# Reordered kernel tail: the seventh slot's final layernorm moves from VectorE to ScalarE, stores are re-sequenced, and TensorE gets filler matmuls

A Trainium2 kernel in raw Bass, reviewed for correctness before it was run.

## The reference

~~~python
import numpy as np
import jax
import jax.numpy as jnp
def _softmax(x, axis=-1):
    return jax.nn.softmax(x, axis=axis)
def _gelu(x):
    return jax.nn.gelu(x, approximate=True)
def _silu(x):
    return jax.nn.silu(x)
def _sigmoid(x):
    return jax.nn.sigmoid(x)
def _layernorm(x, axis=-1, eps=1e-05):
    m = jnp.mean(x, axis=axis, keepdims=True)
    v = jnp.var(x, axis=axis, keepdims=True)
    return (x - m) / jnp.sqrt(v + eps)
def _scatter_add(tgt, idx, src, axis=0):
    return tgt.at[idx].add(src)
def _segment_sum(src, seg, n):
    return jax.ops.segment_sum(src, seg, n)
kernel_name = 'mk_adj_resnorm_d4_adj_r2_0cf339'
def setup_inputs(seed: int=0):
    np.random.seed(seed)
    _w = jnp.asarray
    def _rec_inputs():
        import jax
        import jax.numpy as jnp
        _gk = jax.random.key(seed)
        x = -0.0003929 + 0.9999 * jax.random.normal(jax.random.fold_in(_gk, 1), (32, 256, 128), jnp.float32)
        _a = jax.random.bernoulli(jax.random.fold_in(_gk, 2), 0.0078125, (256, 256))
        _a = jnp.logical_or(_a, jnp.swapaxes(_a, -1, -2))
        _a = jnp.logical_or(_a, jnp.eye(256, dtype=bool))
        _af = _a.astype(jnp.float32)
        _af = _af * jax.random.uniform(jax.random.fold_in(_gk, 3), (256, 256), jnp.float32, 0.05, 1)
        adj = _af
        return (x, adj)
    x, adj = _rec_inputs()
    def _L0_gnn_setup():
        import jax, jax.numpy as jnp
        import numpy as np
        EPS = 1e-05
        def _batchnorm(x, gamma, beta):
            mu = jnp.mean(x, axis=0)
            var = jnp.var(x, axis=0)
            return (x - mu) * jax.lax.rsqrt(var + EPS) * gamma + beta
        key = jax.random.key(seed)
        ks = jax.random.split(key, 4)
        b, n, d, h, o = (32, 1024, 128, 256, 128)
        features = jax.random.normal(ks[0], (b, n, d), dtype=jnp.float32)
        A = jax.random.uniform(ks[1], (n, n), dtype=jnp.float32)
        lim1 = float(np.sqrt(6.0 / (d + h)))
        W1 = jax.random.uniform(ks[2], (h, d), minval=-lim1, maxval=lim1, dtype=jnp.float32)
        b1 = jnp.zeros((h,), jnp.float32)
        lim2 = float(np.sqrt(6.0 / (h + o)))
        W2 = jax.random.uniform(ks[3], (o, h), minval=-lim2, maxval=lim2, dtype=jnp.float32)
        b2 = jnp.zeros((o,), jnp.float32)
        g1 = jnp.ones((h,), jnp.float32)
        be1 = jnp.zeros((h,), jnp.float32)
        g2 = jnp.ones((o,), jnp.float32)
        be2 = jnp.zeros((o,), jnp.float32)
        return {'features': features, 'A': A, 'W1': W1, 'b1': b1, 'g1': g1, 'be1': be1, 'W2': W2, 'b2': b2, 'g2': g2, 'be2': be2}
    _L0_gnn_all = _L0_gnn_setup()
    _L0_gnn_in = {k: v for k, v in _L0_gnn_all.items() if k in ('W1', 'b1', 'g1', 'be1', 'W2', 'b2', 'g2', 'be2')}
    del _L0_gnn_all
    def _L1_gnn_setup():
        import jax, jax.numpy as jnp
        import numpy as np
        BT, N, D, HEADS, E = (512, 64, 128, 4, 256)
        LRELU_SLOPE = 0.2
        EPS = 1e-08
        key = jax.random.key(seed)
        ks = jax.random.split(key, 8)
        d = D
        return {'H': jax.random.normal(ks[0], (BT, N, d), jnp.float32), 'W_lin': jax.random.normal(ks[1], (d, d), jnp.float32) / np.sqrt(d).astype(np.float32), 'W_val': jax.random.normal(ks[2], (d, d), jnp.float32) / np.sqrt(d).astype(np.float32), 'a': jax.random.normal(ks[3], (HEADS, d // HEADS), jnp.float32), 'W_out': jax.random.normal(ks[4], (d, d), jnp.float32) / np.sqrt(d).astype(np.float32), 'A0': jax.random.uniform(ks[5], (N, N), jnp.float32), 'src': jax.random.randint(ks[6], (E,), 0, N, jnp.int32), 'dst': jax.random.randint(ks[7], (E,), 0, N, jnp.int32)}
    _L1_gnn_all = _L1_gnn_setup()
    _L1_gnn_in = {k: v for k, v in _L1_gnn_all.items() if k in ('W_lin', 'W_val', 'a', 'W_out', 'src', 'dst')}
    del _L1_gnn_all
    def _L2_gnn_setup():
        import jax, jax.numpy as jnp
        import numpy as np
        N = 2048
        NFEAT, NHID, NCLASS = (128, 256, 128)
        B = 4
        def _slconv(x, adj, S, W):
            support = jnp.einsum('bnf,fh->bnh', x, W)
            weighting = adj * S
            return jnp.einsum('nm,bmh->bnh', weighting, support)
        key = jax.random.key(seed)
        ks = jax.random.split(key, 6)
        x = jax.random.normal(ks[0], (B, N, NFEAT), dtype=jnp.float32)
        adj = jax.random.uniform(ks[1], (N, N), dtype=jnp.float32)
        S = jnp.ones((N, N), dtype=jnp.float32)
        W1 = jax.random.normal(ks[2], (NFEAT, NHID), dtype=jnp.float32) / np.sqrt(NFEAT)
        W2 = jax.random.normal(ks[3], (NHID, 2 * NHID), dtype=jnp.float32) / np.sqrt(NHID)
        W3 = jax.random.normal(ks[4], (2 * NHID, NCLASS), dtype=jnp.float32) / np.sqrt(2 * NHID)
        return {'x': x, 'adj': adj, 'S': S, 'W1': W1, 'W2': W2, 'W3': W3}
    _L2_gnn_all = _L2_gnn_setup()
    _L2_gnn_in = {k: v for k, v in _L2_gnn_all.items() if k in ('W1', 'W2', 'W3')}
    del _L2_gnn_all
    def _L3_gnn_setup():
        import jax, jax.numpy as jnp
        import numpy as np
        ALPHA = 0.2
        key = jax.random.key(seed)
        k1, k2, k3, k4 = jax.random.split(key, 4)
        B, N, Fin, Fout = (8, 1024, 128, 128)
        h = jax.random.normal(k1, (B, N, Fin), dtype=jnp.float32)
        adj = jax.random.randint(k2, (N, N), 0, 2).astype(jnp.float32)
        adj = jnp.maximum(adj, jnp.eye(N, dtype=jnp.float32))
        def xavier(k, shape, gain=1.414):
            fan_in, fan_out = (shape[0], shape[1])
            a = gain * np.sqrt(6.0 / (fan_in + fan_out))
            return jax.random.uniform(k, shape, dtype=jnp.float32, minval=-a, maxval=a)
        W = xavier(k3, (Fin, Fout))
        a = xavier(k4, (2 * Fout, 1))
        return {'h': h, 'adj_matrix': adj, 'W': W, 'a': a}
    _L3_gnn_all = _L3_gnn_setup()
    _L3_gnn_in = {k: v for k, v in _L3_gnn_all.items() if k in ('W', 'a')}
    del _L3_gnn_all
    return {'x': x, 'adj': adj, 'L0_gnn_W1': _L0_gnn_in['W1'], 'L0_gnn_b1': _L0_gnn_in['b1'], 'L0_gnn_g1': _L0_gnn_in['g1'], 'L0_gnn_be1': _L0_gnn_in['be1'], 'L0_gnn_W2': _L0_gnn_in['W2'], 'L0_gnn_b2': _L0_gnn_in['b2'], 'L0_gnn_g2': _L0_gnn_in['g2'], 'L0_gnn_be2': _L0_gnn_in['be2'], 'L1_gnn_W_lin': _L1_gnn_in['W_lin'], 'L1_gnn_W_val': _L1_gnn_in['W_val'], 'L1_gnn_a': _L1_gnn_in['a'], 'L1_gnn_W_out': _L1_gnn_in['W_out'], 'L1_gnn_src': _L1_gnn_in['src'], 'L1_gnn_dst': _L1_gnn_in['dst'], 'L2_gnn_W1': _L2_gnn_in['W1'], 'L2_gnn_W2': _L2_gnn_in['W2'], 'L2_gnn_W3': _L2_gnn_in['W3'], 'L3_gnn_W': _L3_gnn_in['W'], 'L3_gnn_a': _L3_gnn_in['a']}
def reference(x, adj, L0_gnn_W1, L0_gnn_b1, L0_gnn_g1, L0_gnn_be1, L0_gnn_W2, L0_gnn_b2, L0_gnn_g2, L0_gnn_be2, L1_gnn_W_lin, L1_gnn_W_val, L1_gnn_a, L1_gnn_W_out, L1_gnn_src, L1_gnn_dst, L2_gnn_W1, L2_gnn_W2, L2_gnn_W3, L3_gnn_W, L3_gnn_a):
    import jax
    import jax.numpy as jnp
    def _L0_gnn_ref(features, A, W1, b1, g1, be1, W2, b2, g2, be2):
        import jax, jax.numpy as jnp
        import numpy as np
        EPS = 1e-05
        def _batchnorm(x, gamma, beta):
            mu = jnp.mean(x, axis=0)
            var = jnp.var(x, axis=0)
            return (x - mu) * jax.lax.rsqrt(var + EPS) * gamma + beta
        b, n, d = features.shape
        A_norm = A + jnp.eye(n, dtype=A.dtype)
        deg = jnp.sum(A_norm, axis=0) + jnp.sum(A_norm, axis=1) - jnp.diagonal(A_norm)
        dinv = jax.lax.rsqrt(deg)
        A_hat = A_norm * dinv[:, None] * dinv[None, :]
        agg = jnp.einsum('nm,bmd->bnd', A_hat, features)
        x = agg.reshape(-1, d)
        h = jax.nn.relu(_batchnorm(x @ W1.T + b1, g1, be1))
        out = h @ W2.T + b2
        out = _batchnorm(out, g2, be2)
        return out.reshape(b, n, -1)
    def _L1_gnn_ref(H, W_lin, W_val, a, W_out, A0, src, dst):
        import jax, jax.numpy as jnp
        import numpy as np
        BT, N, D, HEADS, E = (512, 64, 128, 4, 256)
        LRELU_SLOPE = 0.2
        EPS = 1e-08
        bt, n, d = H.shape
        h, dh = a.shape
        Xq = (H @ W_lin.T).reshape(bt, n, h, dh)
        Xv = (H @ W_val.T).reshape(bt, n, h, dh)
        Qs = Xq[:, src]
        Kt = Xq[:, dst]
        e = jnp.einsum('behd,hd->beh', jax.nn.leaky_relu(Qs + Kt, LRELU_SLOPE), a)
        e = e + jnp.log(A0[src, dst] + EPS)[None, :, None]
        e_t = e.transpose(1, 0, 2)
        m = jax.ops.segment_max(e_t, src, num_segments=n)
        ex = jnp.exp(e_t - m[src])
        denom = jax.ops.segment_sum(ex, src, num_segments=n)
        attn = ex / denom[src]
        Vt = Xv[:, dst].transpose(1, 0, 2, 3)
        Y = jax.ops.segment_sum(attn[..., None] * Vt, src, num_segments=n)
        Y = Y.transpose(1, 0, 2, 3).reshape(bt, n, d)
        return Y @ W_out.T
    def _L2_gnn_ref(x, adj, S, W1, W2, W3):
        import jax, jax.numpy as jnp
        import numpy as np
        N = 2048
        NFEAT, NHID, NCLASS = (128, 256, 128)
        B = 4
        def _slconv(x, adj, S, W):
            support = jnp.einsum('bnf,fh->bnh', x, W)
            weighting = adj * S
            return jnp.einsum('nm,bmh->bnh', weighting, support)
        h = jax.nn.relu(_slconv(x, adj, S, W1))
        h = jax.nn.relu(_slconv(h, adj, S, W2))
        return _slconv(h, adj, S, W3)
    def _L3_gnn_ref(h, adj_matrix, W, a):
        import jax, jax.numpy as jnp
        import numpy as np
        ALPHA = 0.2
        Fout = W.shape[1]
        Wh = jnp.einsum('bnf,fo->bno', h, W)
        a1, a2 = (a[:Fout, 0], a[Fout:, 0])
        s1 = Wh @ a1
        s2 = Wh @ a2
        e = s1[:, :, None] + s2[:, None, :]
        e = jnp.where(e >= 0, e, ALPHA * e)
        e = jnp.where(adj_matrix[None] == 0, -jnp.inf, e)
        attention = jax.nn.softmax(e, axis=-1)
        h_prime = jnp.einsum('bij,bjo->bio', attention, Wh)
        return h_prime
    x = _layernorm(x + _L0_gnn_ref(x, adj, L0_gnn_W1, L0_gnn_b1, L0_gnn_g1, L0_gnn_be1, L0_gnn_W2, L0_gnn_b2, L0_gnn_g2, L0_gnn_be2), axis=-1)
    x = _layernorm(x + _L1_gnn_ref(x, L1_gnn_W_lin, L1_gnn_W_val, L1_gnn_a, L1_gnn_W_out, adj, L1_gnn_src, L1_gnn_dst), axis=-1)
    x = _layernorm(x + _L2_gnn_ref(x, adj, adj, L2_gnn_W1, L2_gnn_W2, L2_gnn_W3), axis=-1)
    x = _layernorm(x + _L3_gnn_ref(x, adj, L3_gnn_W, L3_gnn_a), axis=-1)
    return x
_drawn_inputs = setup_inputs
def setup_inputs(seed=0):
    import zlib
    import numpy as np
    out = dict(_drawn_inputs(seed))
    spreads = {'L0_gnn_b1': (0.0, 0.1),
     'L0_gnn_g1': (1.0, 0.2),
     'L0_gnn_be1': (0.0, 0.1),
     'L0_gnn_b2': (0.0, 0.1),
     'L0_gnn_g2': (1.0, 0.2),
     'L0_gnn_be2': (0.0, 0.1)}
    factors = {}
    for name, (base, spread) in spreads.items():
        noise = np.random.default_rng([zlib.crc32(name.encode()), seed]).standard_normal(out[name].shape)
        drawn = base * np.exp(spread * noise) if base else spread * noise
        out[name] = jnp.asarray(drawn.astype(out[name].dtype))
    for name, factor in factors.items():
        out[name] = (out[name] * factor).astype(out[name].dtype)
    return out
~~~

## The kernel before

This version passed the check below.

Parts that the change does not touch are left out, as marked.

~~~python
from contextlib import ExitStack
import concourse.bass as bass
from concourse import mybir
F32 = mybir.dt.float32
F32R = mybir.dt.float32r
I32 = mybir.dt.int32
ALU = mybir.AluOpType
ACT = mybir.ActivationFunctionType
AX_X = mybir.AxisListType.X
P = 128
B, N, D = 32, 256, 128
T = N // P
E = 256
ET = E // P
HEADS = 4
DH = D // HEADS
H0 = 256
H2A, H2B = 256, 512
GA, GB = H2A // P, H2B // P
Q = B // 2
IT = Q // 2
W = 2 * N
BN_EPS = 1e-5
LN_EPS = 1e-5
LOG_EPS = 1e-8
SLOPE = 0.2
BIG = 1e30
def build(nc, x, adj, adj_t, w1_t, w2_t, bn_cols, wv_t, wq_t, a_head, wo_t, src,
          dst, edge_cols, l2w1, l2w2, l2w3, l3w, l3a, l3w_t, out):
    ctx = ExitStack()
    with ctx:
        def sb(name, shape, dt=F32, scope=ctx):
            return scope.enter_context(nc.sbuf_tensor(name, shape, dt))
        def sem(name):
            return ctx.enter_context(nc.semaphore(name))
        def hilo(name, shape, scope=ctx):
            return sb(name + "_hi", shape, F32R, scope), sb(name + "_lo", shape, F32R, scope)
        psum = ctx.enter_context(nc.psum_tensor("psum", [P, 8, 512], F32))
# ... lines 39 to 107 left out
        FIRST_LOADS = 32 * (Q // 4)
# ... lines 109 to 151 left out
        def ln_var_eps(dve, p, ln):
# ... lines 153 to 155 left out
            dve.tensor_scalar(ln.v[:].rearrange("p s k -> p (s k)"), ln.ag[:].rearrange("p s k c -> p (s k) c")[:, :, 1],
                              LN_EPS, None, ALU.add).then_inc(ln.var, 1)
        def ln_power(pool, p, ln):
            pool.wait_ge(ln.var, p + 1 - ln.late)
# ... lines 160 to 162 left out
            pool.tensor_tensor(ln.b[:].rearrange("p s k -> p (s k)"), ln.m[:].rearrange("p s k -> p (s k)"),
                               ln.r[:].rearrange("p s k -> p (s k)"), ALU.mult).then_inc(ln.rstd, 1)
        def first_stats(dve, q, ln):
            dve.wait_ge(ln.added, q + 1)
# ... lines 167 to 169 left out
        def first_moments(dve, q, ln, shared):
# ... lines 171 to 179 left out
            if shared:
                dve.tensor_scalar(ln.m[:, s], ln.ag[:, s, :, 0], -1.0, None, ALU.mult)
            dve.tensor_scalar(ln.v[:, s], ln.ag[:, s, :, 1], LN_EPS, None, ALU.add).then_inc(ln.one_var, 1)
        def first_power(pool, q, ln, shared):
            s = q % 2
            pool.wait_ge(ln.one_var, q + 1)
            pool.tensor_tensor(ln.r[:, s], ln.v[:, s], mhalf[:, 0:4], ALU.pow).then_inc(ln.one_root, 1)
            if shared:
                pool.wait_ge(ln.one_root, q + 1)
                pool.tensor_tensor(ln.b[:, s], ln.m[:, s], ln.r[:, s], ALU.mult).then_inc(ln.one_rstd, 1)
        def first_apply(dve, q, ln, ks, done, by):
            s = q % 2
            dve.wait_ge(ln.one_root, q + 1)
            for k in ks:
                y = xn[:, q, k // 2, k % 2, :]
                i = dve.tensor_scalar(y, y, ln.ag[:, s, k, 0:1], ln.r[:, s, k:k + 1], ALU.subtract, ALU.mult)
            i.then_inc(done, by)
        def first_scale(act, q, ln, ks, done):
            s = q % 2
            act.wait_ge(ln.one_rstd, q + 1)
            for k in ks:
                y = xn[:, q, k // 2, k % 2, :]
                i = act.activation(y, y, ACT.Identity, bias=ln.b[:, s, k:k + 1], scale=ln.r[:, s, k:k + 1])
            i.then_inc(done, 1)
        def ln_root(act, p, ln):
            act.wait_ge(ln.mean, p + 1)
            act.activation(ln.v[:].rearrange("p s k -> p (s k)"), ln.ag[:].rearrange("p s k c -> p (s k) c")[:, :, 1],
                           ACT.Sqrt, bias=eps[:]).then_inc(ln.var, 1)
        def ln_rstd(dve, p, ln):
            dve.wait_ge(ln.var, p + 1)
            dve.reciprocal(ln.r[:], ln.v[:]).then_inc(ln.rstd, 1)
        def ln_apply(dve, y, dst_of, p, s, ln):
            dve.wait_ge(ln.rstd, p + 1 - ln.late)
            for k in range(4):
                i = dve.tensor_scalar(dst_of(k // 2, k % 2), y(s, k // 2, k % 2), ln.ag[:, s, k, 0:1],
                                      ln.r[:, s, k:k + 1], ALU.subtract, ALU.mult)
            i.then_inc(ln.done, 1)
        def ln_scale(act, y, p, s, ln):
            act.wait_ge(ln.rstd, p + 1 - ln.late)
            for k in range(4):
                i = act.activation(y(s, k // 2, k % 2), y(s, k // 2, k % 2), ACT.Identity, bias=ln.b[:, s, k:k + 1],
                                   scale=ln.r[:, s, k:k + 1])
            i.then_inc(ln.done, 1)
        def three(pe, o, lhs, rhs, start, stop):
            pe.matmul(o, lhs[0], rhs[0], start=start, stop=False)
# ... lines 225 to 230 left out
        z_done, z_ready, l_ready = sem("z_done"), sem("z_ready"), sem("l_ready")
        ve_done, ve_out = sem("ve_done"), sem("ve_out")
        sm = sem("softmax_chain")
        sm_exp, sm_t1, sm_t2 = sem("softmax_exp"), sem("scores_turned"), sem("attn_turned")
        wv_ready, wv_hi_ok, wv_lo_ok, y1_done, y1_out, o1_done = sem("wv_ready"), sem("wv_hi_ok"), sem("wv_lo_ok"), sem("y1_done"), sem("y1_out"), sem("o1_done")
        xs_hi, xs_lo = sem("xs_hi"), sem("xs_lo")
        pt_done, pt_hi, pt_lo = sem("pt_done"), sem("pt_hi"), sem("pt_lo")
        h1_done, h1_hi, h1_lo = sem("h1_done"), sem("h1_hi"), sem("h1_lo")
        qt_done, qt_hi, qt_lo = sem("qt_done"), sem("qt_hi"), sem("qt_lo")
        h2_done, h2_out = sem("h2_done"), sem("h2_out")
        s3_done, s3_hi, s3_lo = sem("s3_done"), sem("s3_hi"), sem("s3_lo")
        o2_done = sem("o2_done")
        s12_ok, s2_done, tm_done, m_step = sem("s12_ok"), sem("s2_done"), sem("tm_done"), sem("m_step")
        zt_ready, lk_ready, ex_ready = sem("zt_ready"), sem("lk_ready"), sem("ex_ready")
        exr_done, ext_hi_ok, ext_lo_ok = sem("ex_turned"), sem("ext_hi_ok"), sem("ext_lo_ok")
        x3_hi_ok, x3_lo_ok = sem("x3_hi_ok"), sem("x3_lo_ok")
        ax_done, ax_out, o3_done, r_step = sem("ax_done"), sem("ax_out"), sem("o3_done"), sem("r_step")
        stored = [sem("stored0"), sem("stored1")]
        scaled6, own_ok = sem("scaled6"), sem("own_scores")
        L3_ORDER = (0, 2, 1, 3)
        def row(p):
            return lambda s, t, j: xn[:, 2 * p + s, t, j, :]
        def last_sum(s, t, j):
            return ob[:, s, t, j, :]
        x_nat = x.rearrange("b (t n) d -> n t b d", n=P)
        out_nat = out.rearrange("b (t n) d -> n t b d", n=P)
        aggt, pt, s3 = in_turn(lambda c: hilo("aggt", [P, 2, W], c),
                               lambda c: hilo("pt", [P, 2, W], c), lambda c: hilo("s3", [P, 2, T, 2, D], c))
        x3_lo, l1 = in_turn(lambda c: sb("x3_lo", [P, 2, T, 2, D], F32R, c), lambda c: sb("l1", [P, 2, W], scope=c))
        setup1 = ExitStack()
        edge_i = sb("edge_i", [P, 2, E], I32, scope=setup1)
        edge_f = sb("edge_f", [P, 2, E], scope=setup1)
        key_row = sb("key_row", [P, E], scope=setup1)
        less = sb("less", [P, ET, E], scope=setup1)
        ecol_bc = sb("ecol_bc", [P, 2, ET, P], scope=setup1)
        degm = sb("degm", [P, T, N], scope=setup1)
        degc = sb("degc", [P, 3, T], scope=setup1)
# ... lines 268 to 314 left out
        SMALL = 3
        HALF = P // 2
        SM_STEPS, SM_EXP, SM_RESULT = 10, 5, 9
        block = ctx.enter_context(nc.Block())
        @block.sync
        def _(sp):
            for t in range(T):
                sp.dma_start(adj_sb[:, t, :], adj[t * P:(t + 1) * P, :]).then_inc(s_adj[t], 16)
            def first_load(q, k):
                for t in range(T):
                    sp.dma_start(xn[:, 4 + k, t, :, :], x_nat[:, t, bass.ds(2 * q, 2), :]).then_inc(x_in[k], 16)
            def load_x(s, q):
                for t in range(T):
                    sp.dma_start(xin[:, s, t, :, :], x_nat[:, t, bass.ds(2 * q, 2), :]).then_inc(x_in[s], 16)
            for k in range(2):
                first_load(k, k)
            sp.dma_start(w1_raw[:], w1_t).then_inc(s_first, 16)
            for k in range(2, 4):
                first_load(k, k)
            for k, v in enumerate((src, dst)):
                sp.dma_start(edge_i[:, k, :], v.partition_broadcast(P)).then_inc(s_edge, 16)
            sp.dma_start(ecol_i[:].rearrange("p a t -> p (a t)"), edge_cols).then_inc(s_edge, 16)
            sp.dma_start(w2t[:], w2_t.rearrange("(k p) o -> p k o", p=P)).then_inc(s_small, 16)
            sp.dma_start(bnp[:], bn_cols).then_inc(s_small, 16)
            sp.dma_start(l3a_s[:], l3a).then_inc(s_small, 16)
            with sp.Fori(1, Q // 4) as g:
                for k in range(4):
                    sp.wait_ge(x0_lo, 4 * g + k - 3)
                    first_load(4 * g + k, k)
            sp.wait_ge(x0_lo, Q)
            for s in range(2):
                load_x(s, s)
            with sp.Fori(1, IT) as p:
                for s in range(2):
                    sp.wait_ge(ln0.added, 2 * p + s - 1)
                    load_x(s, 2 * p + s)
            with sp.Fori(0, IT - 2) as p:
                for s in range(2):
                    sp.wait_ge(ln3.done, 2 * p + s + 1)
                    for t in range(T):
                        sp.dma_start(out_nat[:, t, bass.ds(4 * p + 2 * s, 2), :], ob[:, s, t, :, :]).then_inc(stored[s], 16)
            def store_half(p, s, j):
                q = 2 * p + s
                sp.dma_start(out_nat[:, :, 2 * q + j, :], xn[:, q, :, j, :]).then_inc(stored[s], 16)
            for j in range(2):
                sp.wait_ge(ln1.done, 2 * IT + j + 1)
                store_half(IT - 1, 0, j)
            for s in range(2):
                sp.wait_ge(ln3.done, 2 * (IT - 2) + s + 1)
                for j in range(2):
                    store_half(IT - 2, s, j)
            for j in range(2):
                sp.wait_ge(ln1.done, 2 * IT + 2 + j + 1)
                store_half(IT - 1, 1, j)
            for s in range(2):
                sp.wait_ge(stored[s], 32 * IT)
        @block.gpsimd
        def _(pool):
            steps = [0]
            def link(ins):
                steps[0] += 1
                ins.then_inc(pc, 1)
                pool.wait_ge(pc, steps[0])
            pool.memset(ident[:], 0.0).then_inc(pz, 1)
            pool.memset(ones[:], 1.0).then_inc(pz, 1)
            pool.memset(off_diag[:], 1.0).then_inc(pz, 1)
            pool.memset(eps[:], LN_EPS).then_inc(pz, 1)
            pool.wait_ge(pz, 4)
            pool.affine_select(out=ident[:], in_=ident[:], compare_op=ALU.not_equal, fill=1.0, base=0,
                               pattern=[[-1, P]], channel_multiplier=1).then_inc(pz, 1)
            for t in range(T):
# ... lines 386 to 482 left out
            def split_x(p, s, first):
                q = 2 * p + s
                pool.wait_ge(ln1.done, q + 1)
                if not first:
                    pool.wait_ge(pt_done, q - 1)
# ... lines 488 to 491 left out
            def split_x3(p, first):
                for s in range(2):
                    q = 2 * p + s
                    pool.wait_ge(ln2.done, q + 1)
                    if not first:
                        pool.wait_ge(ax_done, q - 1)
# ... lines 498 to 530 left out
            step(IT - 2, two_ahead=False)
            def end_power(n):
                s = n % 2
                pool.wait_ge(ln0.var, IT - 3 + n + 1)
                pool.tensor_tensor(ln0.r[:, s], ln0.v[:, s], mhalf[:, 0:4], ALU.pow).then_inc(ln0.rstd, 1)
            def sixth_shift(s):
                pool.wait_ge(ln0.rstd, IT - 3 + 2 + s + 1)
                pool.tensor_tensor(ln0.b[:, s], ln0.m[:, s], ln0.r[:, s], ALU.mult).then_inc(ln0.root, 1)
            def fin_power(s, j):
                pool.wait_ge(ln1.var, IT - 1 + 2 * s + j + 1)
                pool.tensor_tensor(ln1.r[:, s, j::2], ln1.v[:, s, j::2], mhalf[:, 0:2], ALU.pow).then_inc(ln1.rstd, 1)
            ln_power(pool, IT - 2, ln2)
            ln_power(pool, IT - 3, ln3)
            end_power(0)
            end_power(1)
            for s in range(2):
                end_power(2 + s)
                sixth_shift(s)
            for s in range(2):
                for j in range(2):
                    fin_power(s, j)
        @block.vector
        def _(dve):
            steps = [0]
            def link(ins):
                steps[0] += 1
                ins.then_inc(dc, 1)
                dve.wait_ge(dc, steps[0])
            dve.wait_ge(pz, 7)
            for t in range(T):
                dve.wait_ge(s_adj[t], 32)
                i = dve.scalar_tensor_tensor(out=degm[:, t, :], in0=adj_sb[:, t, :], scalar=1.0, in1=off_diag[:, t, :],
                                             op0=ALU.mult, op1=ALU.mult, accum_out=degc[:, 1, t:t + 1])
            link(i)
            dve.wait_ge(at_ready, T)
            dve.tensor_tensor(degc[:, 2, :], degc[:, 0, :], degc[:, 1, :], ALU.add).then_inc(deg_ready, 1)
            for t in range(T):
                blk = slice(t * P, (t + 1) * P)
                i = dve.tensor_tensor(at1[:, t, blk], at1[:, t, blk], ident[:], ALU.add)
# ... lines 570 to 631 left out
            def bn_link(ins):
                cs[0] += 1
                ins.then_inc(bn_chain, 1)
                dve.wait_ge(bn_chain, cs[0])
            def coefficients(ks, stats, bias, gamma, beta, turn):
                mean, rstd, scale, shift = (bco[:, c, ks] for c in range(4))
                for n, k in enumerate(range(ks.start, ks.stop)):
# ... lines 639 to 641 left out
                if turn == 2:
                    dve.tensor_scalar(bagg[:, ks, 1], bagg[:, ks, 1], BN_EPS, None, ALU.add).then_inc(bn_eps, 1)
                bn_link(dve.tensor_tensor(mean, bagg[:, ks, 0], bias, ALU.add))
                if turn == 2:
# ... lines 646 to 676 left out
            def variance(p, ln, first):
                if not first:
                    wait_apart(dve, dc, ln.done, 2 * p)
                ln_stats(dve, row(p), p, ln)
                ln_var_eps(dve, p, ln)
# ... lines 682 to 706 left out
            def apply0(p):
                dve.wait_ge(ln0.rstd, p + 1 - ln0.late)
                for k in range(4):
                    y = row(p)(0, k // 2, k % 2)
# ... lines 711 to 803 left out
            take_attention(0)
            def add(p, s, done, psum_bank, ln):
                q = 2 * p + s
                dve.wait_ge(done, q + 1)
                dve.tensor_tensor(xn[:, q], bank(psum_bank)[:, 0, :].rearrange("p (t j d) -> p t j d", t=T, j=2), xn[:, q],
                                  ALU.add).then_inc(ln.added, 1)
# ... lines 810 to 847 left out
            def s3_low(p, s):
                dve.wait_ge(s3_hi, 2 * p + s + 1)
                dve.tensor_tensor(s3[1][:, s], bank(s)[:, 0, :].rearrange("p (t j d) -> p t j d", t=T, j=2),
                                  s3[0][:, s], ALU.subtract).then_inc(s3_lo, 1)
            def own_scores(p):
                for s in range(2):
                    q = 2 * p + s
                    wait_apart(dve, dc, ln2.done, q + 1)
                    for c in range(2):
                        for k in range(4):
# ... lines 858 to 868 left out
            def highest(p):
# ... lines 870 to 875 left out
                dve.wait_ge(m_step, 3 * p + 2)
                dve.tensor_scalar(zm[:, 2], zm[:, 1], -1.0, None, ALU.mult).then_inc(m_step, 1)
            def leaky3(p, s):
                dve.wait_ge(zt_ready, 2 * p + s + 1)
# ... lines 880 to 892 left out
            def sum3(p, first):
                dve.wait_ge(r_step, p + 1)
                for s in range(2):
# ... lines 896 to 905 left out
                    i.then_inc(ln3.added, 1)
            def step(p, two_ahead=True, ahead=True, behind=True, two_behind=True, between=None, beside=None, early=None):
                for s in range(2):
                    pt_low(p, s)
# ... lines 910 to 962 left out
            L, M, K = IT - 1, IT - 2, IT - 3
# ... lines 964 to 969 left out
            def end_norm_stats(n):
# ... lines 971 to 984 left out
                if n >= 2:
                    dve.tensor_scalar(ln0.m[:, s], ln0.ag[:, s, :, 0], -1.0, None, ALU.mult)
                dve.tensor_scalar(ln0.v[:, s], ln0.ag[:, s, :, 1], LN_EPS, None, ALU.add).then_inc(ln0.var, 1)
            def fifth_stats(s):
                dve.wait_ge(ln3.added, 2 * K + s + 1)
# ... lines 990 to 998 left out
            def end_norm(s):
                dve.wait_ge(ln0.rstd, IT - 3 + s + 1)
                for k in range(4):
                    y = xn[:, 2 * L + s, k // 2, k % 2, :]
                    i = dve.tensor_scalar(y, y, ln0.ag[:, s, k, 0:1], ln0.r[:, s, k:k + 1], ALU.subtract, ALU.mult)
                i.then_inc(ln0.done, 1)
                dve.wait_ge(ln0.done, s + 1)
            def end_maxima(s):
                dve.wait_ge(s2_done, 2 * L + s + 1)
# ... lines 1008 to 1011 left out
            def end_highest(s):
                dve.wait_ge(tm_done, 2 * L + 4 * s + 4)
                dve.wait_ge(own_ok, 2 + s + 1)
                dve.tensor_tensor(zm[:, 0, s], m3[:, s], s12[:, s, 0, :], ALU.add).then_inc(m_step, 1)
                dve.wait_ge(m_step, 3 * L + 3 * s + 1)
                dve.scalar_tensor_tensor(out=zm[:, 1, s], in0=zm[:, 0, s], scalar=SLOPE, in1=zm[:, 0, s],
                                         op0=ALU.mult, op1=ALU.max).then_inc(m_step, 1)
                dve.wait_ge(m_step, 3 * L + 3 * s + 2)
                dve.tensor_scalar(zm[:, 2, s], zm[:, 1, s], -1.0, None, ALU.mult).then_inc(m_step, 1)
            def end_leaky(s):
                for n, k in enumerate(L3_ORDER):
# ... lines 1023 to 1025 left out
            def end_add(p, s, j, base, r, ok):
                q = 2 * p + s
                dve.wait_ge(o3_done, 2 * M + 2 * (q - 2 * M) + j + 1)
                for t in range(T):
                    k = 2 * t + j
                    i = dve.scalar_tensor_tensor(out=xn[:, q, t, j, :], in0=bank(base + j)[:, 0, N + t * D:N + (t + 1) * D],
                                                 scalar=r[:, s, k:k + 1], in1=xn[:, q, t, j, :], op0=ALU.mult, op1=ALU.add)
                if ok is not None:
                    i.then_inc(ok, 1)
            def fin_norm_stats(s, j):
                n = 2 * s + j + 1
                dve.wait_ge(ln1.added, 2 * IT + n)
                for t in range(T):
                    i = dve.bn_stats(ln1.st[:, s, 2 * t + j, :], xn[:, 2 * L + s, t, j, :])
                i.then_inc(ln1.stats, 1)
                dve.wait_ge(ln1.stats, 2 * (IT - 1) + n)
                for t in range(T):
                    i = dve.bn_aggr(ln1.ag[:, s, 2 * t + j, :], ln1.st[:, s, 2 * t + j, :])
                i.then_inc(ln1.mean, 1)
                dve.wait_ge(ln1.mean, IT - 1 + n)
                dve.tensor_scalar(ln1.v[:, s, j::2], ln1.ag[:, s, j::2, 1], LN_EPS, None, ALU.add).then_inc(ln1.var, 1)
            def fin_norm(s, j):
                dve.wait_ge(ln1.rstd, IT - 1 + 2 * s + j + 1)
                for t in range(T):
                    k = 2 * t + j
                    y = xn[:, 2 * L + s, t, j, :]
                    i = dve.tensor_scalar(y, y, ln1.ag[:, s, k, 0:1], ln1.r[:, s, k:k + 1], ALU.subtract, ALU.mult)
                i.then_inc(ln1.done, 1)
            def slot_sum3(p, s):
                q = 2 * p + s
                dve.wait_ge(r_step, p + 1)
                dve.wait_ge(stored[s], 32 * p)
                dve.wait_ge(o3_done, q + 1)
                for t in range(T):
                    for j in range(2):
                        k = 2 * t + j
                        i = dve.scalar_tensor_tensor(
                            out=ob[:, s, t, j, :], in0=bank(2 * s + 1)[:, 0, k * D:(k + 1) * D], scalar=ri[:, s, k:k + 1],
                            in1=xn[:, q, t, j, :], op0=ALU.mult, op1=ALU.add)
                i.then_inc(ln3.added, 1)
            def slot_maxima(p, s):
                dve.wait_ge(s2_done, 2 * p + s + 1)
                for k in range(4):
                    i = dve.tensor_tensor_reduce(out=soft[:, s, k, :], in0=bank(4 + s)[:, 0, (k % 2) * N:(k % 2 + 1) * N],
                                                 in1=mask[:, k // 2, :], scale=1.0, scalar=-2 * BIG, op0=ALU.add,
                                                 op1=ALU.max, accum_out=m3[:, s, k:k + 1])
                i.then_inc(tm_done, 1)
            for s in range(2):
                pt_low(L, s)
            leaky3(K, 1)
            for s in range(2):
                h1_low(L, s)
            variance(M, ln2, False)
            qt_low(L, 0)
            dve.wait_ge(ln2.rstd, M + 1)
            for k in range(4):
                y = xn[:, 2 * M, k // 2, k % 2, :]
                i = dve.tensor_scalar(y, y, ln2.ag[:, 0, k, 0:1], ln2.r[:, 0, k:k + 1], ALU.subtract, ALU.mult)
            i.then_inc(ln2.done, 1)
            qt_low(L, 1)
            for s in range(2):
                if s == 0:
                    dve.wait_ge(ln2.done, 2 * M + 1)
                else:
                    dve.wait_ge(scaled6, 1)
                dve.wait_ge(exr_done, 2 * K + s + 1)
                slot_scores(M, s, 1, s12_ok)
            turned_low(K)
            weights3(K, False)
            for s in range(2):
                slot_maxima(M, s)
                slot_scores(M, s, 0, own_ok)
            dve.wait_ge(own_ok, 2)
            highest(M)
            slot_sum3(K, 0)
            leaky3(M, 0)
            fifth_stats(0)
            leaky3(M, 1)
            slot_sum3(K, 1)
            s3_low(L, 0)
            fifth_stats(1)
            fifth_moments()
            ln_var_eps(dve, K, ln3)
# ... lines 1109 to 1123 left out
            end_leaky(0)
            slot_scores(L, 1, 0, own_ok)
            end_maxima(1)
            end_highest(1)
            end_leaky(1)
            dve.wait_ge(r_step, M + 1)
            for s in range(2):
                for j in range(2):
                    end_add(M, s, j, 6 - 2 * s, ri, ln3.added if j else None)
                end_norm_stats(2 + s)
            def end_weights(s):
                dve.wait_ge(ex_ready, 2 * L + 2 * s + 2)
                dve.reciprocal(ri_last[:, s], rs[:, s]).then_inc(r_step, 1)
                dve.wait_ge(r_step, L + s + 1)
            end_weights(0)
            for j in range(2):
                end_add(L, 0, j, 2, ri_last, ln1.added)
                fin_norm_stats(0, j)
            end_weights(1)
            for j in range(2):
                fin_norm(0, j)
            for j in range(2):
                end_add(L, 1, j, 0, ri_last, ln1.added)
                fin_norm_stats(1, j)
            for j in range(2):
                fin_norm(1, j)
        @block.scalar
        def _(act):
            def x0_high(q, k):
                act.wait_ge(x_in[k], 32 * (q + 1))
                act.activation(x0[0][:, k % 2], xn[:, 4 + k], ACT.Copy).then_inc(x0_hi, 1)
            def agg_high(q, s):
                act.wait_ge(agg_done, q + 1)
                if isinstance(q, int) and q == 0:
                    for j in range(2):
                        i = act.activation(aggt[0][:, 0, j * N:(j + 1) * N], bank(6 * j)[:, 0, 0:N], ACT.Copy)
                    i.then_inc(agg_hi, 1)
                else:
                    act.activation(aggt[0][:, s, :], bank(s)[:, 0, :], ACT.Copy).then_inc(agg_hi, 1)
# ... lines 1163 to 1172 left out
            act.wait_ge(pz, 12)
            act.activation(root[:], degc[:, 2, :], ACT.Sqrt, bias=ones[:, 0:1]).then_inc(deg_root, 1)
            x0_high(0, 0)
            for t in range(T):
# ... lines 1177 to 1195 left out
            def bn_sqrt(ks, turn):
                act.wait_ge(bn_var, turn)
                act.activation(bco[:, 1, ks], bagg[:, ks, 1], ACT.Sqrt, bias=eps[:]).then_inc(bn_root, 1)
            bn_sqrt(slice(0, 2), 1)
            act.wait_ge(bn1_ready, 1)
            def relu0(q, frm):
                for k in range(H0 // P):
                    act.activation(hraw[:, k, q, :], frm(k), ACT.Relu, bias=bco[:, 3, k:k + 1],
                                   scale=bco[:, 2, k:k + 1]).then_inc(relu_ready, 1)
            for q in range(3):
                relu0(q, lambda k: hraw[:, k, q, :])
# ... lines 1207 to 1231 left out
            def scale0(p):
                act.wait_ge(ln0.rstd, p + 1 - ln0.late)
                for k in range(4):
                    y = row(p)(1, k // 2, k % 2)
                    i = act.activation(y, y, ACT.Identity, bias=ln0.b[:, 1, k:k + 1], scale=ln0.r[:, 1, k:k + 1])
                i.then_inc(ln0_done[1], 2)
            def bn_out_slot(p, s, first):
                q = 2 * p + s
                if not first:
                    act.wait_ge(t1_done, q - 1)
                act.activation(bnt[:, s, :], oraw[:, q, :], ACT.Identity, bias=bco[:, 3, 2:3], scale=bco[:, 2, 2:3]).then_inc(bnt_ready, 1)
            def x1_high(q, j):
                act.wait_ge(ln0_done[j], q + 1)
# ... lines 1245 to 1249 left out
            def xs_high(q):
                act.wait_ge(ln1.done, q + 1)
                act.wait_ge(ln1.one_scaled, q + 1)
                act.activation(xs[0][:, q], xn[:, q], ACT.Copy).then_inc(xs_hi, 1)
            def edge_log():
                act.wait_ge(a_edge_done, 1)
                act.activation(log_a[:], bank(6)[:, 0, 0:E], ACT.Ln, bias=log_eps[:]).then_inc(log_ready, 1)
            def softmax_exp(half):
                act.wait_ge(sm, half * SM_STEPS + SM_EXP)
# ... lines 1259 to 1264 left out
            def y1_turned(p, s, psum_bank):
                act.wait_ge(y1_done, 2 * p + s + 1)
                act.activation(y1t[:, s, :], bank(psum_bank)[:, 0, :], ACT.Copy).then_inc(y1_out, 1)
            act.activation(bnt[:, 0, 0:N], oraw[:, 0, 0:N], ACT.Identity, bias=bco[:, 3, 2:3], scale=bco[:, 2, 2:3]).then_inc(bnt_ready, 1)
            bn_out_slot(0, 1, True)
            for s in range(2):
# ... lines 1271 to 1402 left out
            L, M, K = IT - 1, IT - 2, IT - 3
            def slot_sums(p, s):
                act.wait_ge(tm_done, 2 * p + s + 1)
                act.wait_ge(own_ok, s + 1)
                for k in range(4):
                    i = act.activation(soft[:, s, k, :], soft[:, s, k, :], ACT.Identity, bias=s12[:, s, 0, k:k + 1])
                i.then_inc(zt_ready, 1)
            def end_sums(s):
                act.wait_ge(own_ok, 2 + s + 1)
                for n, k in enumerate(L3_ORDER):
                    act.wait_ge(tm_done, 2 * L + 4 * s + n + 1)
                    act.activation(soft[:, s, k, :], soft[:, s, k, :], ACT.Identity, bias=s12[:, s, 0, k:k + 1]).then_inc(zt_ready, 1)
            def end_exps(s, j):
                act.wait_ge(m_step, 3 * L + 3 * s + 3)
# ... lines 1417 to 1422 left out
            def end_copied(u, j, base):
                act.wait_ge(exr_done, 2 * M + 2 * u + j + 1)
                if u >= 2:
                    act.wait_ge(ax_done, 2 * M + 2 * (u - 2) + j + 1)
                act.activation(h2[:, u % 2, j, :], bank(base + j)[:, 0, :], ACT.Copy).then_inc(ext_hi_ok, 1)
            def end_attended(u, j, base):
                act.wait_ge(ax_done, 2 * M + 2 * u + j + 1)
                act.activation(axt[:, u % 2, j * N:(j + 1) * N], bank(base + j)[:, 0, 0:N], ACT.Copy).then_inc(ax_out, 1)
            for s in range(2):
                pt_high(L, s)
            for s in range(2):
                h1_high(L, s)
            for s in range(2):
                exps(K, s)
                qt_high(L, s)
            act.wait_ge(ln2.rstd, M + 1)
            for k in range(4):
                y = xn[:, 2 * M + 1, k // 2, k % 2, :]
                i = act.activation(y, y, ACT.Identity, bias=ln2.b[:, 1, k:k + 1], scale=ln2.r[:, 1, k:k + 1])
            i.then_inc(scaled6, 1)
            turned_exps(K, 0)
            h2_relu(L, 0, 0)
            h2_relu(L, 0, 1)
            turned_exps(K, 1)
            h2_relu(L, 0, 2)
            h2_relu(L, 0, 3)
            def relu1(g, n):
                act.wait_ge(h2_done, GB * (2 * L + 1) + n)
                act.activation(h2[:, 1, g, :], bank(4 + g)[:, 0, :], ACT.Relu).then_inc(h2_out, 1)
            relu1(2, 1)
            attended(K, 0)
            relu1(3, 2)
            slot_sums(M, 0)
            attended(K, 1)
            slot_sums(M, 1)
            exps(M, 0)
            s3_high(L, 0)
            relu1(0, 3)
# ... lines 1461 to 1466 left out
                    end_copied(u, j, base)
            ln_scale(act, last_sum, K, 1, ln3)
            for j in range(2):
                end_attended(0, j, 6)
            end_sums(0)
            for j in range(2):
                end_attended(1, j, 4)
            end_exps(0, 0)
            end_exps(0, 1)
            end_sums(1)
            end_exps(1, 0)
            for j in range(2):
                end_copied(2, j, 2)
            end_exps(1, 1)
            for j in range(2):
                end_attended(2, j, 2)
            for j in range(2):
                end_copied(3, j, 0)
            for j in range(2):
                end_attended(3, j, 0)
            for s in range(2):
                act.wait_ge(ln0.root, IT - 3 + s + 1)
                for k in range(4):
                    y = row(M)(s, k // 2, k % 2)
                    i = act.activation(y, y, ACT.Identity, bias=ln0.b[:, s, k:k + 1], scale=ln0.r[:, s, k:k + 1])
                i.then_inc(ln3.done, 1)
        @block.tensor
        def _(pe):
            pe.wait_ge(pz, 12)
            def spin(n, psum_bank):
                for _ in range(n):
                    pe.matmul(bank(psum_bank)[:, 0, 0:N], ident[:], iota_row[:], start=True, stop=True)
            spin(4, 7)
            pe.wait_ge(dinv_ready, 1)
            for t in range(T):
                i = pe.transpose(bank(0)[:, 0, t * P:(t + 1) * P], dinv[:, t:t + 1].broadcast_to([P, P]), ident[:])
            i.then_inc(dinv_spread, 1)
            spin(4, 7)
            def aggregate(q, s):
                pe.wait_ge(x0_lo, q + 1)
                for j in range(2):
                    for t in range(T):
                        i = three(pe, bank(s)[:, 0, j * N:(j + 1) * N], [h[:, s, t, j, :] for h in x0],
                                  [h[:, t, :] for h in a_hat], t == 0, t == T - 1)
                i.then_inc(agg_done, 1)
# ... lines 1512 to 1753 left out
            def output3(p, s):
# ... lines 1755 to 1760 left out
                i.then_inc(o3_done, 1)
            def step(p, first=False, ahead=True, behind=True, two_behind=True, beside=None):
                for s in range(2):
                    if two_behind:
# ... lines 1765 to 1838 left out
            L, M, K = IT - 1, IT - 2, IT - 3
# ... lines 1840 to 1900 left out
            for u, base in ((0, 6), (1, 4)):
                pe.wait_ge(ex_ready, 2 * M + u + 1)
                for j in range(2):
                    end_turn(u, u, j, base)
            pe.wait_ge(ln3.added, 2 * K + 2)
            mix_out(L, 1)
            end_spread_scores(0)
            for u, base in ((0, 6), (1, 4)):
                for j in range(2):
                    end_attend(u, j, base)
            for j in range(2):
                end_output(0, j, 6)
            end_spread_scores(1)
            for j in range(2):
                end_output(1, j, 4)
            for j in range(2):
                pe.wait_ge(ex_ready, 2 * L + j + 1)
                end_turn(2, 0, j, 2)
            pe.wait_ge(ex_ready, 2 * L + 3)
            end_turn(3, 1, 0, 0)
            for j in range(2):
                end_attend(2, j, 2)
            pe.wait_ge(ex_ready, 2 * L + 4)
            end_turn(3, 1, 1, 0)
            for j in range(2):
                end_output(2, j, 2)
            for j in range(2):
                end_attend(3, j, 0)
            for j in range(2):
                end_output(3, j, 0)
def kernel(**inputs):
    import numpy as np
    import concourse.bacc as bacc
    from concourse.bass_utils import run_bass_kernel_spmd
    a = {k: np.ascontiguousarray(v) for k, v in inputs.items()}
    arrays = {
        "x": a["x"], "adj": a["adj"], "adj_t": np.ascontiguousarray(a["adj"].T),
# ... lines 1938 to 1949 left out
    aps = {k: nc.dram_tensor("in_" + k, v.shape, mybir.dt.from_np(v.dtype), kind="ExternalInput").ap() for k, v in arrays.items()}
    out = nc.dram_tensor("out_x", (B, N, D), F32, kind="ExternalOutput").ap()
# ... lines 1952 to 1955 left out
~~~

## The change

The tail of the kernel is limited by VectorE, so the normalisation of the next-to-last slot (row `2 * L`) moves to ScalarE as a scale-and-bias activation. VectorE supplies the negated mean, GpSimd the product with the inverse deviation, and a new semaphore `seventh_shift` hands the result on. ScalarE scales the first half of pair M earlier, and the sync queue stores results in the order in which they now become ready. A short run of dummy matmuls keeps TensorE's clock up while it waits for the last exponentials.

~~~diff
--- before.py
+++ after.py
@@ -245,9 +245,9 @@
         exr_done, ext_hi_ok, ext_lo_ok = sem("ex_turned"), sem("ext_hi_ok"), sem("ext_lo_ok")
         x3_hi_ok, x3_lo_ok = sem("x3_hi_ok"), sem("x3_lo_ok")
         ax_done, ax_out, o3_done, r_step = sem("ax_done"), sem("ax_out"), sem("o3_done"), sem("r_step")
         stored = [sem("stored0"), sem("stored1")]
-        scaled6, own_ok = sem("scaled6"), sem("own_scores")
+        end_scaled, own_ok, seventh_shift = sem("end_scaled"), sem("own_scores"), sem("seventh_shift")
         L3_ORDER = (0, 2, 1, 3)
         def row(p):
             return lambda s, t, j: xn[:, 2 * p + s, t, j, :]
         def last_sum(s, t, j):
@@ -355,17 +355,19 @@
                         sp.dma_start(out_nat[:, t, bass.ds(4 * p + 2 * s, 2), :], ob[:, s, t, :, :]).then_inc(stored[s], 16)
             def store_half(p, s, j):
                 q = 2 * p + s
                 sp.dma_start(out_nat[:, :, 2 * q + j, :], xn[:, q, :, j, :]).then_inc(stored[s], 16)
-            for j in range(2):
-                sp.wait_ge(ln1.done, 2 * IT + j + 1)
-                store_half(IT - 1, 0, j)
-            for s in range(2):
+            def store_sixth(s):
                 sp.wait_ge(ln3.done, 2 * (IT - 2) + s + 1)
                 for j in range(2):
                     store_half(IT - 2, s, j)
-            for j in range(2):
-                sp.wait_ge(ln1.done, 2 * IT + 2 + j + 1)
+            store_sixth(0)
+            for j in range(2):
+                sp.wait_ge(end_scaled, j + 2)
+                store_half(IT - 1, 0, j)
+            store_sixth(1)
+            for j in range(2):
+                sp.wait_ge(ln1.done, 2 * IT + j + 1)
                 store_half(IT - 1, 1, j)
             for s in range(2):
                 sp.wait_ge(stored[s], 32 * IT)
         @block.gpsimd
@@ -545,11 +547,14 @@
             end_power(1)
             for s in range(2):
                 end_power(2 + s)
                 sixth_shift(s)
-            for s in range(2):
-                for j in range(2):
-                    fin_power(s, j)
+            for j in range(2):
+                fin_power(0, j)
+                pool.wait_ge(ln1.rstd, IT - 1 + j + 1)
+                pool.tensor_tensor(ln1.b[:, 0, j::2], ln1.m[:, 0, j::2], ln1.r[:, 0, j::2], ALU.mult).then_inc(seventh_shift, 1)
+            for j in range(2):
+                fin_power(1, j)
         @block.vector
         def _(dve):
             steps = [0]
             def link(ins):
@@ -1042,8 +1047,10 @@
                 for t in range(T):
                     i = dve.bn_aggr(ln1.ag[:, s, 2 * t + j, :], ln1.st[:, s, 2 * t + j, :])
                 i.then_inc(ln1.mean, 1)
                 dve.wait_ge(ln1.mean, IT - 1 + n)
+                if s == 0:
+                    dve.tensor_scalar(ln1.m[:, s, j::2], ln1.ag[:, s, j::2, 0], -1.0, None, ALU.mult)
                 dve.tensor_scalar(ln1.v[:, s, j::2], ln1.ag[:, s, j::2, 1], LN_EPS, None, ALU.add).then_inc(ln1.var, 1)
             def fin_norm(s, j):
                 dve.wait_ge(ln1.rstd, IT - 1 + 2 * s + j + 1)
                 for t in range(T):
@@ -1086,9 +1093,9 @@
             for s in range(2):
                 if s == 0:
                     dve.wait_ge(ln2.done, 2 * M + 1)
                 else:
-                    dve.wait_ge(scaled6, 1)
+                    dve.wait_ge(end_scaled, 1)
                 dve.wait_ge(exr_done, 2 * K + s + 1)
                 slot_scores(M, s, 1, s12_ok)
             turned_low(K)
             weights3(K, False)
@@ -1139,10 +1146,8 @@
             for j in range(2):
                 end_add(L, 0, j, 2, ri_last, ln1.added)
                 fin_norm_stats(0, j)
             end_weights(1)
-            for j in range(2):
-                fin_norm(0, j)
             for j in range(2):
                 end_add(L, 1, j, 0, ri_last, ln1.added)
                 fin_norm_stats(1, j)
             for j in range(2):
@@ -1438,9 +1443,9 @@
             act.wait_ge(ln2.rstd, M + 1)
             for k in range(4):
                 y = xn[:, 2 * M + 1, k // 2, k % 2, :]
                 i = act.activation(y, y, ACT.Identity, bias=ln2.b[:, 1, k:k + 1], scale=ln2.r[:, 1, k:k + 1])
-            i.then_inc(scaled6, 1)
+            i.then_inc(end_scaled, 1)
             turned_exps(K, 0)
             h2_relu(L, 0, 0)
             h2_relu(L, 0, 1)
             turned_exps(K, 1)
@@ -1481,16 +1486,27 @@
             for j in range(2):
                 end_attended(2, j, 2)
             for j in range(2):
                 end_copied(3, j, 0)
-            for j in range(2):
-                end_attended(3, j, 0)
-            for s in range(2):
+            def sixth_scaled(s):
                 act.wait_ge(ln0.root, IT - 3 + s + 1)
                 for k in range(4):
                     y = row(M)(s, k // 2, k % 2)
                     i = act.activation(y, y, ACT.Identity, bias=ln0.b[:, s, k:k + 1], scale=ln0.r[:, s, k:k + 1])
                 i.then_inc(ln3.done, 1)
+            def seventh_scaled(j):
+                act.wait_ge(seventh_shift, j + 1)
+                for t in range(T):
+                    k = 2 * t + j
+                    y = row(L)(0, t, j)
+                    i = act.activation(y, y, ACT.Identity, bias=ln1.b[:, 0, k:k + 1], scale=ln1.r[:, 0, k:k + 1])
+                i.then_inc(end_scaled, 1)
+            sixth_scaled(0)
+            for j in range(2):
+                end_attended(3, j, 0)
+            for j in range(2):
+                seventh_scaled(j)
+            sixth_scaled(1)
         @block.tensor
         def _(pe):
             pe.wait_ge(pz, 12)
             def spin(n, psum_bank):
@@ -1915,8 +1931,9 @@
                 end_output(1, j, 4)
             for j in range(2):
                 pe.wait_ge(ex_ready, 2 * L + j + 1)
                 end_turn(2, 0, j, 2)
+            spin(5, 6)
             pe.wait_ge(ex_ready, 2 * L + 3)
             end_turn(3, 1, 0, 0)
             for j in range(2):
                 end_attend(2, j, 2)
~~~

## The check

The check is the build for the chip, then a run in the instruction-level simulator with its race detector on. The run must end, and the outputs must be finite and agree with the reference within bounds. The ways it can end:

A. it passes
B. a data race: two accesses to the same memory (SBUF, PSUM or DRAM) that nothing orders, a PSUM bank conflict among them
C. a semaphore race: a wait that different increments can meet, or an increment or clear that is not ordered with a wait and can change what the wait sees
D. deadlock or hang: instructions wait on each other for ever, whether the build finds the cycle, the simulator stops, or the run times out
E. NaN or inf turns up in an output or on the way
F. wrong values: finite, but they differ from the reference by more than the check allows
G. a read of memory that was never written or still holds another tile's data, or an access out of bounds
H. the build refuses the kernel: no space, an operand or instruction that the hardware rules do not allow, or a check of the builder such as low-precision accumulation
I. the chip stops the program with an error

## The review, before the run

With Q = 16 and IT = 8, the tail indices are L = 7, M = 6, K = 5.

**`end_scaled`.** Only ScalarE increments it, in program order: 1 after the ln2 scale of row 2M+1, then 2 and 3 in `seventh_scaled(0)` and `seventh_scaled(1)`. VectorE waits for 1, and SP waits for `j + 2`. Safe.

**`ln1.done`.** `fin_norm(0, j)` is gone, so the last two increments are 2·IT+1 and 2·IT+2. SP now waits for `2 * IT + j + 1`. Visible earlier waits stop at q+1 ≤ 16. Safe.

**`ln1.rstd` and `seventh_shift`.** GpSimd raises `ln1.rstd` to 8, 9, 10 and 11. Its own waits are `IT - 1 + j + 1` = 8 and 9, each placed after the matching `fin_power(0, j)`. `fin_norm(1, j)` waits for 10 and 11. Safe.

**`ln1.m`, `ln1.b`, `ln1.r`.** VectorE writes `ln1.m[:, 0, j::2]` just before the `ln1.v` write that increments `ln1.var`. The passing ln0 code in `end_norm_stats` does the same. Columns `j::2` are k = 2t + j, matching `seventh_scaled`. Bias is −mean·r and scale is r, so the numerics hold. `ln_power` already uses `m` and `b`.

**Row 2L of `xn`.** The chain is `end_add`, `bn_stats`, `ln1.var`, GpSimd, `seventh_shift`, ScalarE, `end_scaled`, DMA. Every step is ordered.

**`ln3.done`.** `sixth_scaled(0)` gives 13 and `sixth_scaled(1)` gives 14. Both follow VectorE's `end_norm_stats` through `ln0.root`, and the earlier increments are ScalarE's own, in program order, so they are in. The DMA count on `stored` is unchanged at 32·IT per slot.

**Deadlock.** `sixth_scaled(0)` needs `end_add(M, 0, …)`, hence `end_output(0, j, 6)`, whose ScalarE inputs were issued earlier. `seventh_scaled` needs `end_output(2, j, 2)`, which does not need `end_attended(3, …)`. `end_attended(3, …)` still precedes `seventh_scaled`. No cycle.

**`spin(5, 6)`: least trust.** It issues five matmuls into `bank(6)[:, 0, 0:N]` right after `end_turn(2, 0, j, 2)`. Bank 6 still holds a live result. `end_output(0, 0, 6)` put M's slot 0, j = 0 output there. VectorE reads it in `end_add(M, s, j, 6 - 2 * s, ri, …)` with s = 0 as `bank(base + j)[:, 0, N + t * D:N + (t + 1) * D]`, which is bank 6, columns 256 to 511.

The columns differ (0–255 against 256–511), so the values survive. The bank and all four quadrants are the same, though. The Trainium skill's PSUM page says a TensorE write and a VectorE read of one bank and quadrant collide even on disjoint columns.

No visible wait orders the pair. Before the spin, TensorE last waits for `ex_ready` at 2L+1 and 2L+2, from ScalarE's `end_exps(0, 0)` and `end_exps(0, 1)`. Those depend on VectorE's `end_highest(0)` and presumably `end_leaky(0)`. VectorE reaches `end_add(M, 0, 0, …)` only after `slot_scores(L, 1, 0, …)`, `end_maxima(1)`, `end_highest(1)` and `end_leaky(1)`.

`end_leaky(1)` presumably consumes `end_sums(1)`, which ScalarE issues after `end_exps(0, 1)`. The read therefore tends to come after the `ex_ready` value that releases the spin. In the other direction, `end_add` waits on `o3_done`, raised before the spin, so it does not wait for the dummy matmuls either.

The timing is close as well. An fp32 matmul of 256 columns costs several hundred nanoseconds if it takes multiple passes, so five last about 2 µs. The four `end_sums(1)` activations and the leaky chain take a similar time before `end_add` reads bank 6.

The old tail never wrote banks 6 or 7 after `end_output(0, j, 6)`, so it had no reason for a TensorE wait on `ln3.added` at 2M+1. The elided body of `end_turn` could hide one, but a turn into banks 2 and 3 does not need it.

Chances: A 11%, B 82%, C 2%, D 2%, E 0.5%, F 1%, G 0.5%, H 0.5%, I 0.5%.

Forecast: B

## The result

The version failed with a data race.

~~~text
PsumBankConflict: PSUM bank conflict (core 0): DVE READ(psum) and the earlier PE WRITE(psum) both use PSUM bank 6, partitions 0-31, and nothing orders them: the earlier instruction is PE instruction #2888 and engine DVE is only synchronized with PE instructions through #2871. Two engines may not access one 2048-byte PSUM bank within the same 32-partition quadrant at the same time, reads included and whether or not their bytes overlap (here partitions 0-127 on PE and 0-127 on DVE): the bank is one single-ported RAM per partition and the hardware does not arbitrate. On trn2 the NEFF runs to completion and NRT reports TRAINIUM_NC_ERROR_TYPE_PSUM_COLLISION (NRT_EXEC_COMPLETED_WITH_ERR, code 1004), a colliding read can return corrupted data and a colliding Activation or DVE write is mostly dropped; measured for every pairing of a PE write, an Activation read or write and a DVE read or write in one block, clean across quadrants and across banks. Order the two with a semaphore wait, or put them on different banks. (neuron-cc's scheduler fences such pairs, in a pass concourse does not run; Tile serializes the accesses to each PSUM bank.)
Prior Instruction I-5818 :  PE Matmult out=[dt.float32@psum_set+3072:[[4096, 128], [1, 256]]] in=[dt.float32@iota_row_set:[[256, 128], [1, 256]], dt.float32@ident_set:[[128, 128], [1, 128]]] start_tensor_calc=True stop_tensor_calc=True tile_size=(128, 128) tile_position=(0, 0) 
Current Instruction I-2676 : DVE TensorScalarPtr wait:S[o3_done]>=13 out=[dt.float32@keep_x_set+6144:[[8192, 128], [1, 128]]] in=[dt.float32@psum_set+3328:[[4096, 128], [1, 128]], dt.float32@ri_set:[[8, 128], [1, 1]], dt.float32@keep_x_set+6144:[[8192, 128], [1, 128]]] op0=AluOpType.mult reverse0=False op1=AluOpType.add reverse1=False apply_transpose=False is_tensor_scalar_addr=False is_scalar_tensor_tensor=True is_tensor_tensor_scan=False negate_second_output=False 
~~~

## The repair

A later version passed the same check. Against the failing version:

~~~diff
--- before.py
+++ after.py
@@ -1926,19 +1926,19 @@
                     end_attend(u, j, base)
             for j in range(2):
                 end_output(0, j, 6)
             end_spread_scores(1)
             for j in range(2):
                 end_output(1, j, 4)
             for j in range(2):
                 pe.wait_ge(ex_ready, 2 * L + j + 1)
                 end_turn(2, 0, j, 2)
-            spin(5, 6)
+            spin(5, 0)
             pe.wait_ge(ex_ready, 2 * L + 3)
             end_turn(3, 1, 0, 0)
             for j in range(2):
                 end_attend(2, j, 2)
             pe.wait_ge(ex_ready, 2 * L + 4)
             end_turn(3, 1, 1, 0)
             for j in range(2):
                 end_output(2, j, 2)
             for j in range(2):
~~~

## Why

**The fault.** The change adds `spin(5, 6)` on TensorE. Each of its five matmuls writes `bank(6)[:, 0, 0:N]` on all 128 partitions. Bank 6 still holds a result that VectorE has not yet read.

That result comes from `end_output(0, j, 6)` with j = 0. VectorE takes it in `end_add(M, s, j, 6 - 2 * s, ri, ...)` with s = 0 and j = 0, through `bank(base + j)[:, 0, N + t * D:N + (t + 1) * D]`.

**The arithmetic.** Q = 16, IT = 8 and M = 6, so q = 2M = 12. A bank is 512 fp32 values, so bank 6 starts at 3072.

- The PE write at `psum_set+3072`, 256 wide, is columns 0 to 255 of bank 6. Its operands, `iota_row` and `ident`, are those of `spin`.
- The DVE read at `psum_set+3328`, 128 wide, starts at column 256 of bank 6. This is t = 0.
- The output `keep_x_set+6144` is 12 · 512, which is `xn[:, 12, 0, 0, :]`.
- The wait is 2M + 2(q − 2M) + j + 1 = 13, as in `wait:S[o3_done]>=13`.

The reported read is therefore the first instruction of `end_add(M, 0, 0, ...)`. The columns do not overlap, but bank and quadrants are shared, and the checker orders accesses by these.

**Why nothing orders them.** `end_add` waits on `o3_done`. The value 13 is raised by the end of `end_output(0, 0, 6)`, which TensorE issues before the spin, so VectorE does not wait for the dummy matmuls. The message agrees: VectorE is synchronised with PE only through #2871, and the write is #2888.

In the other direction, the read would be announced by `ln3.added` reaching 13, after j = 1. The visible TensorE wait is `pe.wait_ge(ln3.added, 2 * K + 2)`, which is 12. The `ex_ready` waits at 2L + 1 and 2L + 2 release the spin through ScalarE's work on slot 0. VectorE issues `end_add(M, ...)` after `end_leaky(1)`, so those waits do not show that the read is over.

**The repair.** One line changes: `spin(5, 6)` becomes `spin(5, 0)`. This cures the conflict. The dummy matmuls no longer touch bank 6, so the pair in the message no longer exists.

Bank 0 is the bank TensorE writes next, in `end_turn(3, 1, 0, 0)`. ScalarE's later `end_copied(3, j, 0)` with j = 0 waits on `exr_done` for that turn, and the turn follows the spin in TensorE's order. Readers of the new contents are therefore behind the spin.

Earlier readers of bank 0 must also be finished before the spin, which now stands ahead of the wait for `ex_ready` at 2L + 3. The passing run shows that they are ordered. Which wait does it is not worked out here, since part of the code is left out.

**Not part of the fault.** The move of `fin_norm(0, j)` to `seventh_scaled`, the semaphores `end_scaled` and `seventh_shift`, the `ln1.m` and `ln1.b` writes and the new store order all stand unchanged in the version that passed.

**Not settled.** The message does not say which of the five matmuls it names. Only one conflict is reported, so whether the t = 1 read of the same bank would also be reported is not shown. A repair that keeps bank 6 and makes TensorE wait for `ln3.added` at 2M + 1 before the spin was not run. It would also put the filler behind VectorE work.

## On a chip

Yes, if the two overlap in time. The PSUM page of the Trainium skill reports that a TensorE write and a VectorE read of one bank and quadrant raise `PSUM_COLLISION` even on disjoint columns, and that the colliding read can return wrong data, which here would go into the sum in row `2 * M` of `xn`. Whether these two actually meet on a chip depends on timing that nothing above measures.

## The review in hindsight

The review was right about the letter, the line and the reader. The deciding step was to ask what bank 6 still held when the spin was issued, and then to look for an order in both directions: "`end_add` waits on `o3_done`, raised before the spin, so it does not wait for the dummy matmuls either." It also did not let disjoint columns close the question.

One statement was firmer than the visible code allows: "The old tail never wrote banks 6 or 7 after `end_output(0, j, 6)`". `end_spread_scores(1)` runs after that call and its body is left out, so the banks it writes were not checked. The estimate of about 2 µs for the five matmuls was not needed either. The missing order alone makes the race, whatever the durations.

## What to carry to other kernels

Filler matmuls are real writes: they take a PSUM bank and must be ordered against every other engine's use of that bank in the same quadrants, even if nobody reads their output and the columns differ. Before choosing the bank, find every other engine's accesses to it in those quadrants and, for each, the wait that puts it before the filler or the filler before it. Putting the filler ahead of a read also needs columns that differ from the data still to be read and no accumulation group open in that bank in those quadrants, because a matmul that starts a group clears the bank's written bits in the quadrants it writes. A semaphore that TensorE raises before the filler cannot show that the filler is done. A bank that the same engine overwrites next, and whose earlier readers are already waited for, served here.
